# Two-layer block: cross-attention, self-attention, second cross-attention, top-two expert feed-forward

A Trainium2 kernel in raw Bass, and a series of changes to it. Each change is traced through the code, then its result is given.

The kernel runs two batches of 512 tokens through cross-attention, a 16-head self-attention, a second cross-attention and a feed-forward of one main net and two chosen experts. Each of the five engines has its own instruction stream in a `block` function: the tensor engine fills eight PSUM banks, the scalar and vector engines read them, the Pool engine computes powers and scales the values, and the sync engine issues the DMAs. Self-attention is a loop of 32 quads of four score tiles each, rotating over five score banks and 16 `ex` slots, and batch 0's later stages are placed between the quads. The feed-forward is 24 units, each a `hidden` matmul, a Gelu and a `project` that accumulates into `bank[ACC_BANK[b]]`, and batch 1's later stages are placed between the units. Every order between engines comes from counting semaphores, and PSUM banks and several SBUF buffers are reused as those counts allow.

## The inputs

The reference program's inputs, by name, type and shape:

~~~text
x: float32 [2, 512, 128]
ctx_1024: float32 [2, 32, 128]
mask_BxS2_bf0: bool [2, 32]
L0_xattn_Wq: float32 [128, 128]
L0_xattn_bq: float32 [128]
L0_xattn_Wk: float32 [128, 128]
L0_xattn_bk: float32 [128]
L0_ffn_Wq: float32 [128, 128]
L0_ffn_Wk: float32 [128, 128]
L0_ffn_Wv: float32 [128, 128]
L0_ffn_Wo: float32 [128, 128]
L0_ffn_Wff: float32 [128, 128]
L1_xattn_W: float32 [128, 128]
L1_xattn_b: float32 [128]
L1_xattn_D: float32 [1, 128]
L1_ffn_alpha: float32 []
L1_ffn_w_gate: float32 [128, 8]
L1_ffn_b_gate: float32 [8]
L1_ffn_W1m: float32 [128, 512]
L1_ffn_b1m: float32 [512]
L1_ffn_W2m: float32 [512, 128]
L1_ffn_b2m: float32 [128]
L1_ffn_W1e: float32 [8, 128, 512]
L1_ffn_b1e: float32 [8, 512]
L1_ffn_W2e: float32 [8, 512, 128]
L1_ffn_b2e: float32 [8, 128]
~~~

## The kernel

This version passes the check below.

~~~python
from contextlib import ExitStack
import concourse.bass as bass
from concourse import mybir
ALU = mybir.AluOpType
ACT = mybir.ActivationFunctionType
F32 = mybir.dt.float32
BF16 = mybir.dt.bfloat16
U32 = mybir.dt.uint32
AX = mybir.AxisListType
P = 128
B, S, D = 2, 512, 128
T = S // P
KV = 32
HEADS, DH = 16, 8
G, J = 4, 4
E, H, C = 8, 512, 4
NETS = 3
LN_EPS = 1e-5
PARTS = 3
SLOTS = PARTS * PARTS - 1
ROWS = SLOTS * DH
PAIRS = [(0, 0), (0, 1), (1, 0), (1, 1), (0, 2), (1, 2), (2, 0), (2, 1)]
QK_SCALE = (-float(D) ** -0.5, 1.0)
SCORE_BANK = (0, 1, 2, 3, 7)
NSC = len(SCORE_BANK)
NE = 16
QUADS = B * G * T
PV_LAG = 2
WARM = (3, 2, 2, 6, 0, 8, 20)
WARM_TILES = 3
FIRST = dict(wkT=(0, 128), wq0=(128, 128), ctxT=(256, 64), bk=(320, 1), bq=(321, 1))
FIRST_N = 322
REST = dict(wq=(0, 128), wk=(128, 128), wv=(256, 128), wo=(384, 128), woT=(512, 128), wff=(640, 128),
            wxT=(768, 128), wg=(896, E), bx=(904, 1), dx=(905, 1), b1=(906, (E + 1) * C))
REST_N = 906 + (E + 1) * C
def block_kernel(nc, x, xt, ctx, first, rest, w1m, w1e, w2m, w2e, b2, row, mask, out):
    with ExitStack() as stack:
        def sb(name, shape, dt=F32):
            return stack.enter_context(nc.sbuf_tensor(name, shape, dt))
        def sem(name):
            return stack.enter_context(nc.semaphore(name))
        bank = [stack.enter_context(nc.psum_tensor(f"bank{i}", [P, 512], F32)) for i in range(8)]
        ident = sb("ident", [P, P])
        minus_half = sb("minus_half", [P, T])
        minus_one = sb("minus_one", [P, J])
        iota_u = sb("iota_u", [P, E], mybir.dt.int32)
        iota_f = sb("iota_f", [P, E])
        first_sb = sb("first_sb", [P, FIRST_N])
        rest_sb = sb("rest_sb", [P, REST_N])
        ctx_bd = sb("ctx_bd", [P, B, T, D])
        w1 = sb("w1", [P, (E + 1) * H])
        w2 = sb("w2", [P, (E + 1) * H])
        b2_sb = sb("b2_sb", [E + 1, D])
        row_sb = sb("row_sb", [P, E + 1])
        mask_sb = sb("mask_sb", [P, B * KV], mybir.dt.int32)
        mask_bias = sb("mask_bias", [P, B * KV])
        a_sb = sb("a_sb", [P, 2])
        bk_scaled = sb("bk_scaled", [P, 1])
        wq0m = sb("wq0m", [P, 1])
        wq0c = sb("wq0c", [P, D])
        warm_src = sb("warm_src", [P, S], BF16)
        w2_main = sb("w2_main", [P, H])
        wof = sb("wof", [P, 2 * D])
        key0 = sb("key0", [P, B * KV])
        fold = sb("fold", [P, 2 * B * KV])
        key2 = sb("key2", [P, B * KV])
        def fw(name):
            at, n = FIRST[name]
            return first_sb[:, at:at + n]
        def rw(name):
            at, n = REST[name]
            return rest_sb[:, at:at + n]
        xr = sb("xr", [P, B, T, D])
        xn = sb("xn", [P, B, T, D])
        xT = sb("xT", [P, B, S])
        x3T = xn[:].rearrange("p b t d -> p b (t d)")
        stats = sb("stats", [P, B, T, 6])
        mv = sb("mv", [P, B, T, 2])
        veps = sb("veps", [P, B, T])
        rstd = sb("rstd", [P, B, T])
        sm = sb("sm", [P, B, T, KV])
        smx = sb("smx", [P, B, T])
        pr = sb("pr", [P, B, T, KV])
        prT = sb("prT", [P, B, P])
        keyT = sb("keyT", [P, B, S])
        early = sb("early", [P, 2, B, 2, S])
        left = early[:, 0]
        w1s, w2s = early[:, 0], early[:, 1]
        parts = sb("parts", [P, B * 2 * PARTS * S], BF16)
        qkp = parts[:].rearrange("p (b c s) -> p b c s", b=B, c=2 * PARTS)
        hid = parts[:, 0:4 * 2 * S].bitcast(F32).rearrange("p (u s) -> p u s", u=4)
        qks = sb("qks", [B * ROWS, HEADS, 2, S], BF16)
        v = sb("v", [P, B, T, J, KV])
        vn = sb("vn", [P, G, T * J, KV])
        ex = sb("ex", [P, NE, S])
        neg_max = sb("neg_max", [P, QUADS * J])
        sums = sb("sums", [P, QUADS * J])
        rsum = sb("rsum", [P, QUADS * J])
        oT = parts[:, 4 * 2 * S:].bitcast(F32).rearrange("p (b s) -> p b s", b=B)
        sq = early[:, 1].rearrange("p b w (a d) -> p b (w a) d", d=D)
        ss = sb("ss", [P, B, T, 2])
        farg = sb("farg", [P, B, 2, T])
        fz = sb("fz", [P, B, T])
        gz = early[:, 0].rearrange("p b w (a d) -> p b (w a) d", d=D)[:, :, 0:T]
        xsum = sb("xsum", [P, B])
        logit = sb("logit", [P, B, E])
        lmax = sb("lmax", [P, B, 2])
        prob = sb("prob", [P, B, E])
        top = sb("top", [P, B, 8])
        top_i = sb("top_i", [P, B, 8], U32)
        top_f = sb("top_f", [P, B, 2])
        gate = sb("gate", [P, B, 4])
        coef = sb("coef", [P, B, E + 1])
        coef2 = sb("coef2", [P, B, E])
        coefT = sb("coefT", [E + 1, B, P])
        b1s = sb("b1s", [P, B, 2, C])
        res = xT[:].rearrange("p b (t d) -> p b t d", t=T)
        ld_first, ld_rest, ld_small = sem("ld_first"), sem("ld_rest"), sem("ld_small")
        ld_ctx, ld_w1, ld_w2, ld_b2 = sem("ld_ctx"), sem("ld_w1"), sem("ld_w2"), sem("ld_b2")
        ld_x = [sem(f"ld_x{b}") for b in range(B)]
        ld_xT = [sem(f"ld_xT{b}") for b in range(B)]
        rsum_done = sem("rsum_done")
        warm_zero, wq0c_done, main_scaled = sem("warm_zero"), sem("wq0c_done"), sem("main_scaled")
        st_out = sem("st_out")
        const_done = sem("const_done")
        bd_zero = sem("bd_zero")
        pool_step = sem("pool_step")
        v_step = sem("v_step")
        a_step = sem("a_step")
        keys_mm, key0_done, fold_mm, fold_done, key2_mm, key2_done, wof_mm, prep_done = (
            sem(n) for n in ("keys_mm", "key0_done", "fold_mm", "fold_done", "key2_mm", "key2_done",
                             "wof_mm", "prep_done"))
        KINDS = ("cross0", "self", "cross1", "ffn")
        var_done = {k: sem(f"var_{k}") for k in KINDS}
        rstd_done = {k: sem(f"rstd_{k}") for k in KINDS}
        xn_done = {k: sem(f"xn_{k}") for k in KINDS}
        xT_mm = {k: sem(f"xT_mm_{k}") for k in KINDS}
        xT_done = {k: sem(f"xT_{k}") for k in KINDS}
        CROSS = ("cross0", "cross1")
        sc_mm = {k: sem(f"sc_mm_{k}") for k in CROSS}
        shifted = {k: sem(f"shifted_{k}") for k in CROSS}
        expd = {k: sem(f"expd_{k}") for k in CROSS}
        pr_done = {k: sem(f"pr_{k}") for k in CROSS}
        prT_mm = {k: sem(f"prT_mm_{k}") for k in CROSS}
        prT_done = {k: sem(f"prT_{k}") for k in CROSS}
        av_mm = {k: sem(f"av_mm_{k}") for k in CROSS}
        x_done = {k: sem(f"x_{k}") for k in CROSS}
        key_mm, key_done = sem("key_mm"), sem("key_done")
        q_mm, k_mm, v_mm = sem("q_mm"), sem("k_mm"), sem("v_mm")
        p1_done, r1_done, p2_done, p3_done = (sem(n) for n in ("p1_done", "r1_done", "p2_done", "p3_done"))
        v_done = sem("v_done")
        stacked = [sem(f"stacked{b}") for b in range(B)]
        score_mm, max_done, exp_done, vn_done, pv_done = (
            sem(n) for n in ("score_mm", "max_done", "exp_done", "vn_done", "pv_done"))
        oT_done, z_mm, sq_done, farg_done, fz_done, gelu_done = (
            sem(n) for n in ("oT_done", "z_mm", "sq_done", "farg_done", "fz_done", "gelu_done"))
        logit_mm, logit_done, pexp_done, coef_done, coefT_mm, coefT_done, chosen = (
            sem(n) for n in ("logit_mm", "logit_done", "pexp_done", "coef_done", "coefT_mm",
                             "coefT_done", "chosen"))
        hid_mm, hid_done, hid_used, acc_mm, res_done = (
            sem(n) for n in ("hid_mm", "hid_done", "hid_used", "acc_mm", "res_done"))
        T_BANK = {"self": (0, 3), "cross1": (4, 5), "ffn": (4, 5)}
        S_BANK = {"cross0": (1, 4), "cross1": (4, 1)}
        O_BANK = {"cross0": (2, 5), "cross1": (6, 0)}
        Q_BANK, K_BANK, V_BANK = (1, 4), (2, 5), (6, 7)
        OT_BANK = (4, 5)
        Z_BANK = ((4, 6), (0, 1))
        KEY_BANK = (6, 0)
        GATE_BANK = (6, 1)
        H_BANK = (2, 3, 7)
        ACC_BANK = (4, 5)
        WARM_BANK = 3
        def tile_of(i):
            return i // (G * T * J), i // (T * J) % G, i // J % T, i % J
        block = stack.enter_context(nc.Block())
        @block.sync
        def _(sp):
            sp.dma_start(first_sb[:], first).then_inc(ld_first, 16)
            for b in range(B):
                sp.dma_start(xr[:, b], x[b].rearrange("(t p) d -> p t d", p=P)).then_inc(ld_x[b], 16)
                sp.dma_start(xT[:, b], xt[:, b]).then_inc(ld_xT[b], 16)
            sp.wait_ge(bd_zero, 1)
            for t in range(T):
                sp.dma_start(ctx_bd[KV * t:KV * t + KV, :, t, :],
                             ctx.rearrange("b k d -> k b d")).then_inc(ld_ctx, 16)
            sp.dma_start(rest_sb[:], rest).then_inc(ld_rest, 16)
            sp.dma_start(row_sb[:], row.broadcast_to([P, E + 1])).then_inc(ld_small, 16)
            sp.dma_start(mask_sb[:], mask.broadcast_to([P, B * KV])).then_inc(ld_small, 16)
            sp.dma_start(b2_sb[:], b2).then_inc(ld_b2, 16)
            part_done = (p1_done, p2_done, p3_done)
            for b in range(B):
                for n, (cq, ck) in enumerate(PAIRS):
                    sp.wait_ge(part_done[max(cq, ck)], 2 * b + 2)
                    step = PARTS + ck - cq
                    r = ROWS * b + DH * n
                    sp.dma_start(qks[r:r + DH], qkp[:, b, cq:PARTS + ck + 1:step]).then_inc(stacked[b], 16)
            sp.dma_start(w1[:, 0:H], w1m).then_inc(ld_w1, 16)
            sp.dma_start(w1[:, H:].rearrange("d (e h) -> d e h", e=E),
                         w1e.rearrange("e d h -> d e h")).then_inc(ld_w1, 16)
            sp.dma_start(w2[:, 0:H].rearrange("p (c d) -> p c d", c=C),
                         w2m.rearrange("(c p) d -> p c d", p=P)).then_inc(ld_w2, 16)
            sp.dma_start(w2[:, H:].rearrange("p (e d) -> p e d", e=E * C),
                         w2e.rearrange("e (c p) d -> p (e c) d", p=P)).then_inc(ld_w2, 16)
            for b in range(B):
                sp.wait_ge(res_done, b + 1)
                sp.dma_start(out[b].rearrange("(t p) d -> p t d", p=P), res[:, b]).then_inc(st_out, 16)
            sp.wait_ge(st_out, 16 * B)
        @block.gpsimd
        def _(pool):
            nc.gpsimd.memset(warm_src[:], 0.0).then_inc(warm_zero, 1)
            nc.gpsimd.memset(minus_half[:], -0.5)
            nc.gpsimd.memset(minus_one[:], -1.0)
            nc.gpsimd.memset(ident[:], 0.0).then_inc(pool_step, 1)
            nc.gpsimd.memset(ctx_bd[:], 0.0).then_inc(bd_zero, 1)
            pool.wait_ge(pool_step, 1)
            nc.gpsimd.affine_select(out=ident[:], in_=ident[:], compare_op=ALU.not_equal, fill=1.0, base=0,
                                    pattern=[[-1, P]], channel_multiplier=1).then_inc(const_done, 1)
            nc.gpsimd.iota(iota_u[:], pattern=[[1, E]], base=0, channel_multiplier=0).then_inc(const_done, 1)
            def rstd_of(kind, b):
                pool.wait_ge(var_done[kind], b + 1)
                nc.gpsimd.tensor_tensor(rstd[:, b], veps[:, b], minus_half[:], ALU.pow).then_inc(rstd_done[kind], 1)
            rstd_of("cross0", 0)
            rstd_of("cross0", 1)
            nc.gpsimd.memset(vn[:], 0.0).then_inc(const_done, 1)
            rstd_of("self", 0)
            rstd_of("self", 1)
            def norm_values(quad):
                b, g, kt, _ = tile_of(J * quad)
                if quad == 0:
                    pool.wait_ge(v_done, B)
                    pool.wait_ge(const_done, 3)
                if b:
                    pool.wait_ge(pv_done, quad - G * T + 1)
                a, z = J * quad, J * quad + J
                pool.wait_ge(exp_done, z)
                nc.gpsimd.tensor_tensor(rsum[:, a:z], sums[:, a:z], minus_one[:], ALU.pow).then_inc(rsum_done, 1)
                pool.wait_ge(rsum_done, quad + 1)
                nc.gpsimd.tensor_tensor(vn[:, g, J * kt:J * kt + J, DH * g:DH * g + DH],
                                        v[:, b, kt, :, DH * g:DH * g + DH],
                                        rsum[:, a:z].unsqueeze(2).broadcast_to([P, J, DH]),
                                        ALU.mult).then_inc(vn_done, 1)
            def norm_z(b):
                pool.wait_ge(farg_done, b + 1)
                nc.gpsimd.tensor_tensor(fz[:, b], farg[:, b, 1], minus_half[:], ALU.pow).then_inc(fz_done, 1)
            for quad in range(QUADS):
                norm_values(quad)
                if quad == 18:
                    norm_z(0)
                if quad == 20:
                    rstd_of("cross1", 0)
                if quad == 27:
                    rstd_of("ffn", 0)
            norm_z(1)
            rstd_of("cross1", 1)
            rstd_of("ffn", 1)
        @block.scalar
        def _(act):
            def copy_xT(kind, b):
                act.wait_ge(xT_mm[kind], b + 1)
                src = bank[T_BANK[kind][b]][:]
                if kind == "ffn":
                    nc.scalar.activation(x3T[:, b], src, ACT.Copy,
                                         accum_out=xsum[:, b:b + 1]).then_inc(xT_done[kind], 1)
                else:
                    nc.scalar.activation(xT[:, b], src, ACT.Copy).then_inc(xT_done[kind], 1)
            def cross_exp(kind, b):
                act.wait_ge(shifted[kind], b + 1)
                nc.scalar.activation(pr[:, b], sm[:, b], ACT.Exp).then_inc(expd[kind], 1)
            def cross_prT(kind, b):
                act.wait_ge(prT_mm[kind], b + 1)
                nc.scalar.activation(prT[:, b], bank[S_BANK[kind][b]][:, P:2 * P], ACT.Copy).then_inc(prT_done[kind], 1)
            def split(b):
                for which, ready, src in ((0, q_mm, Q_BANK), (1, k_mm, K_BANK)):
                    act.wait_ge(ready, b + 1)
                    nc.scalar.activation(qkp[:, b, PARTS * which], bank[src[b]][:], ACT.Copy,
                                         scale=QK_SCALE[which]).then_inc(p1_done, 1)
            def split_rest(b):
                for which in range(2):
                    act.wait_ge(r1_done, 2 * b + which + 1)
                    nc.scalar.activation(qkp[:, b, PARTS * which + 1], left[:, b, which], ACT.Copy).then_inc(p2_done, 1)
            def exps(quad):
                for i in range(J * quad, J * quad + J):
                    act.wait_ge(max_done, i + 1)
                    if i >= NE:
                        act.wait_ge(pv_done, (i - NE) // J + 1)
                    nc.scalar.activation(ex[:, i % NE], bank[SCORE_BANK[i % NSC]][:], ACT.Exp, bias=neg_max[:, i:i + 1],
                                         scale=-1.0, accum_out=sums[:, i:i + 1]).then_inc(exp_done, 1)
            def squares(b):
                act.wait_ge(z_mm, b + 1)
                for half in range(2):
                    nc.scalar.activation(sq[:, b, 4 * half:4 * half + 4].rearrange("p a d -> p (a d)"),
                                         bank[Z_BANK[b][half]][:], ACT.Square).then_inc(sq_done, 1)
            def gelu_z(b):
                act.wait_ge(fz_done, b + 1)
                for t in range(T):
                    at = (t % 2) * 2 * D + D
                    nc.scalar.activation(gz[:, b, t], bank[Z_BANK[b][t // 2]][:, at:at + D], ACT.Gelu,
                                         scale=fz[:, b, t:t + 1]).then_inc(gelu_done, 1)
            def relu_key(b):
                act.wait_ge(key_mm, b + 1)
                nc.scalar.activation(keyT[:, b], bank[KEY_BANK[b]][:], ACT.Relu, bias=rw("bx")).then_inc(key_done, 1)
            def gate_exp(b):
                act.wait_ge(logit_done, b + 1)
                nc.scalar.activation(prob[:, b], logit[:, b], ACT.Exp, bias=lmax[:, b, 0:1],
                                     accum_out=lmax[:, b, 1:2]).then_inc(pexp_done, 1)
            def copy_coefT(b):
                act.wait_ge(coefT_mm, b + 1)
                nc.scalar.activation(coefT[:, b], bank[GATE_BANK[b]][0:E + 1, P:2 * P], ACT.Copy).then_inc(coefT_done, 1)
            def hidden_gelu(u):
                b, net, c = u // (NETS * C), u // C % NETS, u % C
                act.wait_ge(hid_mm, u + 1)
                if u >= 4:
                    act.wait_ge(hid_used, u - 3)
                if net == 0:
                    bias = rw("b1")[:, c:c + 1]
                else:
                    act.wait_ge(chosen, b + 1)
                    bias = b1s[:, b, net - 1, c:c + 1]
                nc.scalar.activation(hid[:, u % 4], bank[H_BANK[u % 3]][:], ACT.Gelu_apprx_tanh,
                                     bias=bias).then_inc(hid_done, 1)
            act.wait_ge(ld_first, 16)
            nc.scalar.activation(bk_scaled[:], fw("bk"), ACT.Copy, scale=1.0 / 32.0).then_inc(a_step, 1)
            act.wait_ge(a_step, 1)
            act.wait_ge(keys_mm, 1)
            nc.scalar.activation(key0[:], bank[0][:, 0:B * KV], ACT.Identity, bias=bk_scaled[:, 0:1],
                                 scale=1.0 / 32.0).then_inc(key0_done, 1)
            act.wait_ge(fold_mm, 1)
            nc.scalar.activation(fold[:], bank[7][:, 0:2 * B * KV], ACT.Copy).then_inc(fold_done, 1)
            for b in range(B):
                cross_exp("cross0", b)
            for b in range(B):
                cross_prT("cross0", b)
            copy_xT("self", 0)
            split(0)
            copy_xT("self", 1)
            split_rest(0)
            split(1)
            split_rest(1)
            for b in range(B):
                act.wait_ge(v_mm, b + 1)
                nc.scalar.activation(v[:, b].rearrange("p t j c -> p (t j c)"), bank[V_BANK[b]][:], ACT.Copy).then_inc(v_done, 1)
            for quad in range(QUADS):
                exps(quad)
                if quad == 18:
                    squares(0)
                if quad == 19:
                    gelu_z(0)
                if quad == 22:
                    copy_xT("cross1", 0)
                if quad == 24:
                    relu_key(0)
                if quad == 25:
                    cross_exp("cross1", 0)
                if quad == 27:
                    cross_prT("cross1", 0)
                if quad == 30:
                    copy_xT("ffn", 0)
            gate_exp(0)
            hidden_gelu(0)
            squares(1)
            hidden_gelu(1)
            gelu_z(1)
            copy_coefT(0)
            for u in range(2, B * NETS * C):
                hidden_gelu(u)
                if u == 4:
                    copy_xT("cross1", 1)
                if u == 5:
                    relu_key(1)
                if u == 6:
                    cross_exp("cross1", 1)
                if u == 7:
                    cross_prT("cross1", 1)
                if u == 10:
                    copy_xT("ffn", 1)
                if u == 11:
                    gate_exp(1)
                if u == 14:
                    copy_coefT(1)
        @block.vector
        def _(dve):
            links = [0]
            def link(ins):
                links[0] += 1
                ins.then_inc(v_step, 1)
                dve.wait_ge(v_step, links[0])
            def layer_norm(kind, b):
                if kind == "cross0":
                    dve.wait_ge(ld_x[b], 16)
                for t in range(T):
                    last = nc.vector.bn_stats(stats[:, b, t], xr[:, b, t])
                link(last)
                for t in range(T):
                    last = nc.vector.bn_aggr(mv[:, b, t], stats[:, b, t])
                link(last)
                nc.vector.tensor_scalar(veps[:, b], mv[:, b, :, 1], LN_EPS, None, ALU.add).then_inc(var_done[kind], 1)
            def normalise(kind, b):
                dve.wait_ge(rstd_done[kind], b + 1)
                for t in range(T):
                    nc.vector.tensor_scalar(xn[:, b, t], xr[:, b, t], mv[:, b, t, 0:1], rstd[:, b, t:t + 1],
                                            ALU.subtract, ALU.mult).then_inc(xn_done[kind], 1)
            def softmax_in(kind, b):
                if kind == "cross0" and b == 0:
                    dve.wait_ge(fold_done, 1)
                bias = fold[:, B * KV + KV * b:B * KV + KV * b + KV] if kind == "cross0" else mask_bias[:, KV * b:KV * b + KV]
                dve.wait_ge(sc_mm[kind], b + 1)
                ps = bank[S_BANK[kind][b]][:, 0:T * KV].rearrange("p (t k) -> p t k", t=T)
                if kind == "cross0":
                    dve.wait_ge(rstd_done[kind], b + 1)
                    link(nc.vector.tensor_tensor(sm[:, b], ps, rstd[:, b].unsqueeze(2).broadcast_to([P, T, KV]), ALU.mult))
                    ps = sm[:, b]
                link(nc.vector.tensor_tensor(sm[:, b], ps, bias.unsqueeze(1).broadcast_to([P, T, KV]), ALU.add))
                link(nc.vector.tensor_reduce(smx[:, b], sm[:, b], AX.X, ALU.max))
                nc.vector.tensor_tensor(sm[:, b], sm[:, b], smx[:, b].unsqueeze(2).broadcast_to([P, T, KV]),
                                        ALU.subtract).then_inc(shifted[kind], 1)
            def softmax_out(kind, b):
                dve.wait_ge(expd[kind], b + 1)
                link(nc.vector.tensor_reduce(smx[:, b], pr[:, b], AX.X, ALU.add))
                link(nc.vector.reciprocal(smx[:, b], smx[:, b]))
                nc.vector.tensor_tensor(pr[:, b], pr[:, b], smx[:, b].unsqueeze(2).broadcast_to([P, T, KV]),
                                        ALU.mult).then_inc(pr_done[kind], 1)
            def cross_add(kind, b):
                dve.wait_ge(av_mm[kind], b + 1)
                xf = xr[:, b].rearrange("p t d -> p (t d)")
                nc.vector.tensor_tensor(xf, bank[O_BANK[kind][b]][:], xf, ALU.add).then_inc(x_done[kind], 1)
                dve.wait_ge(x_done[kind], b + 1)
            def centre_wq0():
                dve.wait_ge(ld_first, 16)
                link(nc.vector.tensor_reduce(wq0m[:], fw("wq0"), AX.X, ALU.add))
                link(nc.vector.tensor_scalar(wq0m[:], wq0m[:], 1.0 / D, None, ALU.mult))
                nc.vector.tensor_scalar(wq0c[:], fw("wq0"), wq0m[:, 0:1], None, ALU.subtract).then_inc(wq0c_done, 1)
            def prep_rest():
                dve.wait_ge(ld_rest, 16)
                dve.wait_ge(key2_mm, 1)
                link(nc.vector.tensor_scalar(key2[:], bank[5][:, 0:B * KV], rw("bx"), 0.0, ALU.add, ALU.max))
                nc.vector.tensor_scalar(key2[:], key2[:], rw("dx"), None, ALU.mult).then_inc(key2_done, 1)
                nc.vector.tensor_copy(wof[:, 0:D], rw("wo"))
                dve.wait_ge(wof_mm, 1)
                nc.vector.tensor_copy(wof[:, D:], bank[6][:, 0:D]).then_inc(prep_done, 1)
                dve.wait_ge(ld_small, 32)
                nc.vector.tensor_scalar(mask_bias[:], mask_sb[:], -1e30, None, ALU.mult)
                link(nc.vector.tensor_scalar(a_sb[:, 0:1], row_sb[:, E:E + 1], 0.1, 1.0, ALU.max, ALU.min))
                nc.vector.tensor_scalar(a_sb[:, 1:2], a_sb[:, 0:1], -1.0, 1.0, ALU.mult, ALU.add)
                dve.wait_ge(const_done, 3)
                link(nc.vector.tensor_copy(iota_f[:], iota_u[:]))
            def split(b):
                for which, src in ((0, Q_BANK), (1, K_BANK)):
                    dve.wait_ge(p1_done, 2 * b + which + 1)
                    nc.vector.scalar_tensor_tensor(left[:, b, which], bank[src[b]][:], QK_SCALE[which],
                                                   qkp[:, b, PARTS * which], ALU.mult, ALU.subtract).then_inc(r1_done, 1)
                for which in range(2):
                    dve.wait_ge(p2_done, 2 * b + which + 1)
                    nc.vector.tensor_tensor(qkp[:, b, PARTS * which + 2], left[:, b, which],
                                            qkp[:, b, PARTS * which + 1], ALU.subtract).then_inc(p3_done, 1)
            def score_max(quad):
                for i in range(J * quad, J * quad + J):
                    dve.wait_ge(score_mm, i + 1)
                    nc.vector.tensor_reduce(neg_max[:, i:i + 1], bank[SCORE_BANK[i % NSC]][:], AX.X, ALU.min).then_inc(max_done, 1)
            def copy_oT(b):
                dve.wait_ge(pv_done, (b + 1) * G * T)
                nc.vector.tensor_copy(oT[:, b], bank[OT_BANK[b]][:]).then_inc(oT_done, 1)
            def norms(b):
                dve.wait_ge(sq_done, 2 * b + 2)
                link(nc.vector.tensor_reduce(ss[:, b].rearrange("p t c -> p (t c)"), sq[:, b], AX.X, ALU.add))
                link(nc.vector.tensor_scalar(farg[:, b, 0], ss[:, b, :, 0], 1e-24, 1e-24, ALU.max, ALU.mult))
                nc.vector.scalar_tensor_tensor(farg[:, b, 1], farg[:, b, 0], 1e-37, ss[:, b, :, 1],
                                               ALU.max, ALU.max).then_inc(farg_done, 1)
            def self_add(b):
                dve.wait_ge(gelu_done, T * (b + 1))
                xf = xr[:, b].rearrange("p t d -> p (t d)")
                link(nc.vector.tensor_tensor(xf, xf, gz[:, b].rearrange("p t d -> p (t d)"), ALU.add))
            def gating(b):
                dve.wait_ge(logit_mm, b + 1)
                link(nc.vector.scalar_tensor_tensor(logit[:, b], bank[GATE_BANK[b]][:, 0:E], 1.0 / S, row_sb[:, 0:E],
                                                    ALU.mult, ALU.add))
                nc.vector.tensor_reduce(lmax[:, b, 0:1], logit[:, b], AX.X, ALU.max, negate=True).then_inc(logit_done, 1)
                dve.wait_ge(pexp_done, b + 1)
                link(nc.vector.reciprocal(gate[:, b, 0:1], lmax[:, b, 1:2]))
                link(nc.vector.tensor_scalar(prob[:, b], prob[:, b], gate[:, b, 0:1], None, ALU.mult))
                link(nc.vector.max(top[:, b], prob[:, b]))
                link(nc.vector.max_index(top_i[:, b], top[:, b], prob[:, b]))
                nc.vector.tensor_copy(top_f[:, b], top_i[:, b, 0:2])
                link(nc.vector.tensor_tensor(gate[:, b, 1:2], top[:, b, 0:1], top[:, b, 1:2], ALU.add))
                link(nc.vector.reciprocal(gate[:, b, 1:2], gate[:, b, 1:2]))
                link(nc.vector.tensor_scalar(gate[:, b, 2:4], top[:, b, 0:2], gate[:, b, 1:2], a_sb[:, 1:2],
                                             ALU.mult, ALU.mult))
                nc.vector.tensor_copy(coef[:, b, 0:1], a_sb[:, 0:1])
                nc.vector.tensor_scalar(coef[:, b, 1:], iota_f[:], top_f[:, b, 0:1], gate[:, b, 2:3],
                                        ALU.is_equal, ALU.mult)
                link(nc.vector.tensor_scalar(coef2[:, b], iota_f[:], top_f[:, b, 1:2], gate[:, b, 3:4],
                                             ALU.is_equal, ALU.mult))
                nc.vector.tensor_tensor(coef[:, b, 1:], coef[:, b, 1:], coef2[:, b], ALU.add).then_inc(coef_done, 1)
                if b == 0:
                    dve.wait_ge(ld_w1, 32)
                    dve.wait_ge(ld_w2, 32)
                for k in range(2):
                    e = dve.value_load(top_i[0:1, b, k:k + 1], min_val=0, max_val=E - 1)
                    nc.vector.tensor_copy(w1s[:, b, k], w1[:, bass.ds(e * H + H, H)])
                    nc.vector.tensor_scalar(w2s[:, b, k], w2[:, bass.ds(e * H + H, H)], gate[:, b, 2 + k:3 + k], None,
                                            ALU.mult)
                    last = nc.vector.tensor_copy(b1s[:, b, k], rest_sb[:, bass.ds(e * C + REST["b1"][0] + C, C)])
                last.then_inc(chosen, 1)
            def result(b):
                dve.wait_ge(acc_mm, b + 1)
                nc.vector.tensor_tensor(res[:, b].rearrange("p t d -> p (t d)"), bank[ACC_BANK[b]][:],
                                        xr[:, b].rearrange("p t d -> p (t d)"), ALU.add).then_inc(res_done, 1)
            centre_wq0()
            for b in range(B):
                layer_norm("cross0", b)
            for b in range(B):
                softmax_in("cross0", b)
            for b in range(B):
                softmax_out("cross0", b)
            prep_rest()
            cross_add("cross0", 0)
            layer_norm("self", 0)
            cross_add("cross0", 1)
            normalise("self", 0)
            layer_norm("self", 1)
            normalise("self", 1)
            for b in range(B):
                split(b)
            for quad in range(QUADS):
                score_max(quad)
                if quad == 12:
                    dve.wait_ge(ld_w2, 32)
                    nc.vector.tensor_scalar(w2_main[:], w2[:, 0:H], a_sb[:, 0:1], None, ALU.mult).then_inc(main_scaled, 1)
                if quad == 17:
                    copy_oT(0)
                if quad == 19:
                    norms(0)
                if quad == 21:
                    self_add(0)
                    layer_norm("cross1", 0)
                if quad == 22:
                    normalise("cross1", 0)
                if quad == 25:
                    softmax_in("cross1", 0)
                if quad == 26:
                    softmax_out("cross1", 0)
                if quad == 28:
                    cross_add("cross1", 0)
                    layer_norm("ffn", 0)
                if quad == 29:
                    normalise("ffn", 0)
            gating(0)
            copy_oT(1)
            norms(1)
            self_add(1)
            layer_norm("cross1", 1)
            normalise("cross1", 1)
            softmax_in("cross1", 1)
            softmax_out("cross1", 1)
            cross_add("cross1", 1)
            layer_norm("ffn", 1)
            normalise("ffn", 1)
            gating(1)
            result(0)
            result(1)
        @block.tensor
        def _(pe):
            def transposes(kind, b):
                dst = bank[T_BANK[kind][b]]
                for t in range(T):
                    pe.wait_ge(xn_done[kind], T * b + t + 1)
                    last = pe.transpose(dst[:, P * t:P * t + P], xn[:, b, t], ident[:])
                last.then_inc(xT_mm[kind], 1)
            def cross_scores(kind, b):
                src, key = (xT, fold) if kind == "cross0" else (keyT, key2)
                if kind == "cross0":
                    pe.wait_ge(ld_xT[b], 16)
                    pe.wait_ge(fold_done, 1)
                else:
                    pe.wait_ge(key_done, b + 1)
                for t in range(T):
                    last = pe.matmul(bank[S_BANK[kind][b]][:, KV * t:KV * t + KV], src[:, b, P * t:P * t + P],
                                     key[:, KV * b:KV * b + KV], start=True, stop=True)
                last.then_inc(sc_mm[kind], 1)
            def cross_prT(kind, b):
                pe.wait_ge(pr_done[kind], b + 1)
                pe.transpose(bank[S_BANK[kind][b]][:, P:2 * P], pr[:, b].rearrange("p t k -> p (t k)"),
                             ident[:]).then_inc(prT_mm[kind], 1)
            def cross_av(kind, b):
                pe.wait_ge(prT_done[kind], b + 1)
                pe.matmul(bank[O_BANK[kind][b]][:], prT[:, b], ctx_bd[:, b].rearrange("p t d -> p (t d)"),
                          start=True, stop=True).then_inc(av_mm[kind], 1)
            def warm(n):
                for _ in range(n):
                    pe.matmul(bank[WARM_BANK][:], warm_src[:, 0:P], warm_src[:], start=True, stop=True)
            pe.wait_ge(warm_zero, 1)
            warm(WARM[0])
            pe.wait_ge(ld_first, 16)
            pe.matmul(bank[0][:, 0:B * KV], fw("wkT"), fw("ctxT"), start=True, stop=True).then_inc(keys_mm, 1)
            warm(WARM[1])
            pe.wait_ge(key0_done, 1)
            pe.wait_ge(wq0c_done, 1)
            pe.matmul(bank[7][:, 0:B * KV], wq0c[:], key0[:], start=True, stop=True)
            pe.matmul(bank[7][:, B * KV:2 * B * KV], fw("bq").broadcast_to([P, P]), key0[:],
                      start=True, stop=True).then_inc(fold_mm, 1)
            warm(WARM[2])
            for b in range(B):
                cross_scores("cross0", b)
            warm(WARM[3])
            pe.wait_ge(ld_rest, 16)
            pe.matmul(bank[5][:, 0:B * KV], rw("wxT"), fw("ctxT"), start=True, stop=True).then_inc(key2_mm, 1)
            pe.matmul(bank[6][:, 0:D], rw("woT"), rw("wff"), start=True, stop=True).then_inc(wof_mm, 1)
            pe.wait_ge(const_done, 1)
            for b in range(B):
                cross_prT("cross0", b)
            warm(WARM[4])
            pe.wait_ge(ld_ctx, 16 * T)
            for b in range(B):
                if b:
                    pe.wait_ge(key2_done, 1)
                cross_av("cross0", b)
            warm(WARM[5])
            def project_qk(b):
                pe.wait_ge(xT_done["self"], b + 1)
                pe.matmul(bank[Q_BANK[b]][:], rw("wq"), xT[:, b], start=True, stop=True).then_inc(q_mm, 1)
                pe.matmul(bank[K_BANK[b]][:], rw("wk"), xT[:, b], start=True, stop=True).then_inc(k_mm, 1)
            transposes("self", 0)
            project_qk(0)
            transposes("self", 1)
            project_qk(1)
            pe.wait_ge(prep_done, 1)
            for b in range(B):
                for t in range(T):
                    last = pe.matmul(bank[V_BANK[b]][:, D * t:D * t + D], xT[:, b, P * t:P * t + P], rw("wv"),
                                     start=True, stop=True)
                last.then_inc(v_mm, 1)
            warm(WARM[6])
            def scores(quad):
                for i in range(J * quad, J * quad + J):
                    b, g, kt, j = tile_of(i)
                    h = J * j + g
                    if i % (G * T * J) == 0:
                        if b == 0:
                            pe.wait_ge(r1_done, 2 * B)
                        pe.wait_ge(stacked[b], 16 * SLOTS)
                    if i == NSC - 1:
                        pe.wait_ge(v_done, B)
                    if i >= NSC:
                        pe.wait_ge(exp_done, i - NSC + 1)
                    if j < WARM_TILES:
                        pe.matmul(bank[SCORE_BANK[i % NSC]][:], warm_src[:, 0:P], warm_src[:], start=True, stop=True)
                    pe.matmul(bank[SCORE_BANK[i % NSC]][:], qks[ROWS * b:ROWS * b + ROWS, h, 1, P * kt:P * kt + P],
                              qks[ROWS * b:ROWS * b + ROWS, h, 0],
                              start=True, stop=True).then_inc(score_mm, 1)
            def values(quad):
                b, g, kt, _ = tile_of(J * quad)
                pe.wait_ge(vn_done, quad + 1)
                for j in range(J):
                    i = J * quad + j
                    last = pe.matmul(bank[OT_BANK[b]][32 * j:32 * j + 32, :], vn[:, g, J * kt + j], ex[:, i % NE],
                                     start=(g == 0 and kt == 0), stop=(g == G - 1 and kt == T - 1),
                                     skip_group_check=True)
                last.then_inc(pv_done, 1)
            def combine(b):
                pe.wait_ge(oT_done, b + 1)
                if b:
                    pe.wait_ge(exp_done, QUADS * J)
                for t in range(T):
                    at = (t % 2) * 2 * D
                    last = pe.matmul(bank[Z_BANK[b][t // 2]][:, at:at + 2 * D], oT[:, b, P * t:P * t + P], wof[:],
                                     start=True, stop=True)
                last.then_inc(z_mm, 1)
            def keys(b):
                pe.wait_ge(xT_done["cross1"], b + 1)
                pe.matmul(bank[KEY_BANK[b]][:], rw("wxT"), xT[:, b], start=True, stop=True).then_inc(key_mm, 1)
            def gate_logits(b):
                pe.wait_ge(xT_done["ffn"], b + 1)
                pe.matmul(bank[GATE_BANK[b]][:, 0:E], xsum[:, b:b + 1].broadcast_to([P, P]), rw("wg"),
                          start=True, stop=True).then_inc(logit_mm, 1)
            def turn_coef(b):
                pe.wait_ge(coef_done, b + 1)
                pe.matmul(bank[GATE_BANK[b]][0:E + 1, P:2 * P], coef[:, b], ident[:, 0:1].broadcast_to([P, P]),
                          start=True, stop=True).then_inc(coefT_mm, 1)
            UN = B * NETS * C
            def hidden(u):
                b, net, c = u // (NETS * C), u // C % NETS, u % C
                if c == 0 and net == 1:
                    pe.wait_ge(chosen, b + 1)
                if c == 0 and net == 0:
                    pe.wait_ge(xT_done["ffn"], b + 1)
                if u == 0:
                    pe.wait_ge(ld_w1, 32)
                    pe.wait_ge(exp_done, QUADS * J)
                if u >= 3:
                    pe.wait_ge(hid_done, u - 2)
                w = w1[:, P * c:P * c + P] if net == 0 else w1s[:, b, net - 1, P * c:P * c + P]
                pe.matmul(bank[H_BANK[u % 3]][:], w, x3T[:, b], start=True, stop=True).then_inc(hid_mm, 1)
            def project(u):
                b, net, c = u // (NETS * C), u // C % NETS, u % C
                acc = bank[ACC_BANK[b]]
                pe.wait_ge(hid_done, u + 1)
                if u == 0:
                    pe.wait_ge(main_scaled, 1)
                w = w2_main if net == 0 else w2s[:, b, net - 1]
                for t in range(T):
                    last = pe.matmul(acc[:, D * t:D * t + D], hid[:, u % 4, P * t:P * t + P],
                                     w[:, D * c:D * c + D], start=(net == 0 and c == 0 and t == 0), stop=False,
                                     skip_group_check=True)
                last.then_inc(hid_used, 1)
                if net == NETS - 1 and c == C - 1:
                    if b == 0:
                        pe.wait_ge(ld_b2, 16)
                    pe.wait_ge(coefT_done, b + 1)
                    for t in range(T):
                        last = pe.matmul(acc[:, D * t:D * t + D], coefT[:, b], b2_sb[:], start=False, stop=(t == T - 1),
                                         skip_group_check=True)
                    last.then_inc(acc_mm, 1)
            def feed(u):
                if u < UN:
                    hidden(u)
                if u:
                    project(u - 1)
            for quad in range(QUADS):
                scores(quad)
                if quad >= PV_LAG:
                    values(quad - PV_LAG)
                if quad == 18:
                    combine(0)
                if quad == 23:
                    transposes("cross1", 0)
                if quad == 24:
                    keys(0)
                if quad == 25:
                    cross_scores("cross1", 0)
                if quad == 27:
                    cross_prT("cross1", 0)
                if quad == 28:
                    cross_av("cross1", 0)
                if quad == 30:
                    transposes("ffn", 0)
            values(QUADS - 2)
            gate_logits(0)
            feed(0)
            values(QUADS - 1)
            combine(1)
            feed(1)
            turn_coef(0)
            for u in range(2, UN + 1):
                feed(u)
                if u == 4:
                    transposes("cross1", 1)
                if u == 5:
                    keys(1)
                if u == 6:
                    cross_scores("cross1", 1)
                if u == 7:
                    cross_prT("cross1", 1)
                    cross_av("cross1", 1)
                if u == 10:
                    transposes("ffn", 1)
                    gate_logits(1)
                if u == 14:
                    turn_coef(1)
def kernel(**inputs):
    import numpy as np
    import concourse.bacc as bacc
    from concourse.bass_utils import run_bass_kernel_spmd
    a = {k: np.asarray(val) for k, val in inputs.items()}
    col = lambda n: a[n].reshape(-1, 1)
    by_row = lambda w: w.reshape(D, HEADS, DH).transpose(0, 2, 1).reshape(D, D)
    b1 = np.concatenate([a["L1_ffn_b1m"].reshape(1, H), a["L1_ffn_b1e"]]).reshape(E + 1, C, P)
    mask = np.zeros((B * KV, 4), np.uint8)
    mask[:, 0] = a["mask_BxS2_bf0"].reshape(B * KV).view(np.uint8)
    host = dict(
        x=a["x"],
        xt=a["x"].transpose(2, 0, 1),
        ctx=a["ctx_1024"],
        first=np.concatenate([a["L0_xattn_Wk"].T, a["L0_xattn_Wq"], a["ctx_1024"].reshape(B * KV, D).T,
                              col("L0_xattn_bk"), col("L0_xattn_bq")], axis=1),
        rest=np.concatenate([by_row(a["L0_ffn_Wq"]), by_row(a["L0_ffn_Wk"]), a["L0_ffn_Wv"], a["L0_ffn_Wo"], a["L0_ffn_Wo"].T,
                             a["L0_ffn_Wff"], a["L1_xattn_W"].T, a["L1_ffn_w_gate"], col("L1_xattn_b"),
                             col("L1_xattn_D"), b1.transpose(2, 0, 1).reshape(P, (E + 1) * C)], axis=1),
        w1m=a["L1_ffn_W1m"],
        w1e=a["L1_ffn_W1e"],
        w2m=a["L1_ffn_W2m"],
        w2e=a["L1_ffn_W2e"],
        b2=np.concatenate([a["L1_ffn_b2m"].reshape(1, D), a["L1_ffn_b2e"]]),
        row=np.concatenate([a["L1_ffn_b_gate"].reshape(1, E), a["L1_ffn_alpha"].reshape(1, 1)], axis=1),
        mask=mask.reshape(1, 4 * B * KV).view(np.int32),
    )
    nc = bacc.Bacc("TRN2", target_bir_lowering=False, num_devices=1)
    arrays, args = {}, []
    for name, arr in host.items():
        arr = np.ascontiguousarray(arr)
        arrays[f"in_{name}"] = arr
        args.append(nc.dram_tensor(f"in_{name}", arr.shape, mybir.dt.from_np(arr.dtype), kind="ExternalInput").ap())
    args.append(nc.dram_tensor("out_0", (B, S, D), F32, kind="ExternalOutput").ap())
    block_kernel(nc, *args)
    r = run_bass_kernel_spmd(nc, [arrays], core_ids=[0])
    return r.results[0]["out_0"]
~~~

## The check

Each version is built for the chip and then run in the instruction-level simulator with its race detector on. The run must end, and the outputs must be finite and agree with the reference within bounds. A version can fail by a data race (a PSUM bank conflict among them), a semaphore race, a deadlock, NaN or inf, wrong values, a read of memory that it has not written, or a refusal by the build. The simulator fills memory that was never written with NaN and refuses most reads of bytes that still belong to an earlier tile.

## Change 1, to the kernel above

~~~diff
--- before.py
+++ after.py
@@ -55,6 +55,7 @@
         mask_sb = sb("mask_sb", [P, B * KV], mybir.dt.int32)
         mask_bias = sb("mask_bias", [P, B * KV])
         a_sb = sb("a_sb", [P, 2])
+        xrr = sb("xrr", [P, S], mybir.dt.float32r)
         bk_scaled = sb("bk_scaled", [P, 1])
         wq0m = sb("wq0m", [P, 1])
         wq0c = sb("wq0c", [P, D])
@@ -357,6 +358,8 @@
                     copy_xT("ffn", 0)
             gate_exp(0)
             hidden_gelu(0)
+            act.wait_ge(pv_done, B * G * T)
+            nc.scalar.activation(oT[:, 1], bank[OT_BANK[1]][:], ACT.Copy).then_inc(oT_done, 1)
             squares(1)
             hidden_gelu(1)
             gelu_z(1)
@@ -373,7 +376,6 @@
                     cross_prT("cross1", 1)
                 if u == 10:
                     copy_xT("ffn", 1)
-                if u == 11:
                     gate_exp(1)
                 if u == 14:
                     copy_coefT(1)
@@ -495,13 +497,13 @@
                     dve.wait_ge(ld_w2, 32)
                 for k in range(2):
                     e = dve.value_load(top_i[0:1, b, k:k + 1], min_val=0, max_val=E - 1)
-                    nc.vector.tensor_copy(w1s[:, b, k], w1[:, bass.ds(e * H + H, H)])
+                    nc.vector.tensor_copy(w1s[:, b, k].bitcast(mybir.dt.float32r), w1[:, bass.ds(e * H + H, H)])
                     nc.vector.tensor_scalar(w2s[:, b, k], w2[:, bass.ds(e * H + H, H)], gate[:, b, 2 + k:3 + k], None,
                                             ALU.mult)
                     last = nc.vector.tensor_copy(b1s[:, b, k], rest_sb[:, bass.ds(e * C + REST["b1"][0] + C, C)])
                 last.then_inc(chosen, 1)
             def result(b):
-                dve.wait_ge(acc_mm, b + 1)
+                dve.wait_ge(hid_used, (b + 1) * NETS * C)
                 nc.vector.tensor_tensor(res[:, b].rearrange("p t d -> p (t d)"), bank[ACC_BANK[b]][:],
                                         xr[:, b].rearrange("p t d -> p (t d)"), ALU.add).then_inc(res_done, 1)
             centre_wq0()
@@ -526,7 +528,8 @@
                     dve.wait_ge(ld_w2, 32)
                     nc.vector.tensor_scalar(w2_main[:], w2[:, 0:H], a_sb[:, 0:1], None, ALU.mult).then_inc(main_scaled, 1)
                 if quad == 17:
-                    copy_oT(0)
+                    dve.wait_ge(pv_done, G * T)
+                    nc.vector.tensor_copy(oT[:, 0], bank[OT_BANK[0]][:]).then_inc(oT_done, 1)
                 if quad == 19:
                     norms(0)
                 if quad == 21:
@@ -544,7 +547,6 @@
                 if quad == 29:
                     normalise("ffn", 0)
             gating(0)
-            copy_oT(1)
             norms(1)
             self_add(1)
             layer_norm("cross1", 1)
@@ -696,19 +698,18 @@
                 if u == 0:
                     pe.wait_ge(main_scaled, 1)
                 w = w2_main if net == 0 else w2s[:, b, net - 1]
-                for t in range(T):
-                    last = pe.matmul(acc[:, D * t:D * t + D], hid[:, u % 4, P * t:P * t + P],
-                                     w[:, D * c:D * c + D], start=(net == 0 and c == 0 and t == 0), stop=False,
-                                     skip_group_check=True)
-                last.then_inc(hid_used, 1)
-                if net == NETS - 1 and c == C - 1:
+                if net == NETS - 1 and c == 0:
                     if b == 0:
                         pe.wait_ge(ld_b2, 16)
                     pe.wait_ge(coefT_done, b + 1)
                     for t in range(T):
-                        last = pe.matmul(acc[:, D * t:D * t + D], coefT[:, b], b2_sb[:], start=False, stop=(t == T - 1),
-                                         skip_group_check=True)
-                    last.then_inc(acc_mm, 1)
+                        pe.matmul(acc[:, D * t:D * t + D], coefT[:, b], b2_sb[:], start=False, stop=False,
+                                  skip_group_check=True)
+                for t in range(T):
+                    last = pe.matmul(acc[:, D * t:D * t + D], hid[:, u % 4, P * t:P * t + P],
+                                     w[:, D * c:D * c + D], start=(net == 0 and c == 0 and t == 0),
+                                     stop=(net == NETS - 1 and c == C - 1 and t == T - 1), skip_group_check=True)
+                last.then_inc(hid_used, 1)
             def feed(u):
                 if u < UN:
                     hidden(u)
~~~

The change moves the oT[:, 1] copy to the scalar engine, runs gate_exp(1) one unit earlier, writes w1s as float32r, issues the b2_sb matmuls earlier in project, and makes result wait on hid_used. Two things are to be checked: whether hid_used at (b + 1) * NETS * C follows every matmul into ACC_BANK[b], and whether the scalar engine's new pv_done wait can be met before combine(1) needs oT_done.

In the new `project`, the four `b2_sb` matmuls for batch 0 go out at unit 8, ahead of that unit's own. Units 9 to 11 follow, and the last matmul of unit 11 carries the twelfth `hid_used` increment. The Trainium skill, page "TensorE: Matmul & The Clock Gate", states that matmuls complete in program order, so 12 = (0 + 1) * 3 * 4 follows every write into bank 4. Unit 23 closes bank 5 likewise at 24. The earlier `coefT_done` waits are met: `turn_coef(b)` and `copy_coefT(b)` stand before units 2 and 15.

On the tensor engine `gate_logits(0)` and `feed(0)` precede `values(QUADS - 1)`, so `gate_exp(0)` and `hidden_gelu(0)` finish and the scalar engine reaches its wait. `values(QUADS - 1)` needs `vn_done` 32, which rests on `exp_done` 128, already counted. It raises `pv_done` to 32; the scalar copy makes `oT_done` 2, and `combine(1)` proceeds.

`gate_exp(1)` follows `copy_xT("ffn", 1)`, which releases `gate_logits(1)` after `feed(10)`; `gating(1)` needs no later unit to raise `logit_done`. The float32r view of `w1s` covers the same bytes, which `hidden` still reads as F32.

Verdict: it passes the check.

Result: the version passed the check.

## Change 2, to the kernel above

~~~diff
--- before.py
+++ after.py
@@ -244,11 +244,11 @@
                 nc.gpsimd.tensor_tensor(fz[:, b], farg[:, b, 1], minus_half[:], ALU.pow).then_inc(fz_done, 1)
             for quad in range(QUADS):
                 norm_values(quad)
-                if quad == 18:
+                if quad == 19:
                     norm_z(0)
-                if quad == 20:
+                if quad == 21:
                     rstd_of("cross1", 0)
-                if quad == 27:
+                if quad == 29:
                     rstd_of("ffn", 0)
             norm_z(1)
             rstd_of("cross1", 1)
@@ -343,11 +343,11 @@
                 exps(quad)
                 if quad == 18:
                     squares(0)
-                if quad == 19:
+                if quad == 20:
                     gelu_z(0)
                 if quad == 22:
                     copy_xT("cross1", 0)
-                if quad == 24:
+                if quad == 23:
                     relu_key(0)
                 if quad == 25:
                     cross_exp("cross1", 0)
@@ -357,23 +357,23 @@
                     copy_xT("ffn", 0)
             gate_exp(0)
             hidden_gelu(0)
+            hidden_gelu(1)
             squares(1)
-            hidden_gelu(1)
+            hidden_gelu(2)
             gelu_z(1)
             copy_coefT(0)
-            for u in range(2, B * NETS * C):
+            for u in range(3, B * NETS * C):
                 hidden_gelu(u)
-                if u == 4:
+                if u == 6:
                     copy_xT("cross1", 1)
-                if u == 5:
+                if u == 7:
                     relu_key(1)
-                if u == 6:
+                if u == 8:
                     cross_exp("cross1", 1)
-                if u == 7:
+                if u == 9:
                     cross_prT("cross1", 1)
-                if u == 10:
+                if u == 11:
                     copy_xT("ffn", 1)
-                if u == 11:
                     gate_exp(1)
                 if u == 14:
                     copy_coefT(1)
@@ -554,8 +554,8 @@
             cross_add("cross1", 1)
             layer_norm("ffn", 1)
             normalise("ffn", 1)
+            result(0)
             gating(1)
-            result(0)
             result(1)
         @block.tensor
         def _(pe):
@@ -732,25 +732,27 @@
                     cross_av("cross1", 0)
                 if quad == 30:
                     transposes("ffn", 0)
+                if quad == 31:
+                    gate_logits(0)
+            feed(0)
             values(QUADS - 2)
-            gate_logits(0)
-            feed(0)
+            feed(1)
             values(QUADS - 1)
+            feed(2)
             combine(1)
-            feed(1)
             turn_coef(0)
-            for u in range(2, UN + 1):
+            for u in range(3, UN + 1):
                 feed(u)
-                if u == 4:
+                if u == 6:
                     transposes("cross1", 1)
-                if u == 5:
+                if u == 7:
                     keys(1)
-                if u == 6:
+                if u == 8:
                     cross_scores("cross1", 1)
-                if u == 7:
+                if u == 9:
                     cross_prT("cross1", 1)
                     cross_av("cross1", 1)
-                if u == 10:
+                if u == 11:
                     transposes("ffn", 1)
                     gate_logits(1)
                 if u == 14:
~~~

The change shifts several calls to other quads and units on three engines, starts feed before the last values calls, and puts result(0) ahead of gating(1). Two things are to be checked: whether exp_done can reach QUADS * J for feed(0) before values(QUADS - 2) is issued, and whether acc_mm can reach 1 for result(0) while gate_exp(1) still waits on logit_done from gating(1).

`feed(0)` now comes straight after quad 31, when `values(29)` has been issued. `hidden(0)` waits for `exp_done` 128. For i = 124 to 127 `exps(31)` waits for `pv_done` (i - 16) // 4 + 1 = 28, which `values(27)` gives, and for `max_done` up to 128, which rests on `scores(31)` ahead of `feed(0)`. So 128 is reached without `values(QUADS - 2)`. `combine(1)` now stands behind `feed(2)`, whose `project(1)` needs `hid_done` 2; `hidden_gelu(0)` and `hidden_gelu(1)` give it ahead of `squares(1)`. The quad moves also close: `relu_key(0)` after `exps(23)` needs `keys(0)`, which stands behind `scores(24)` and its wait for `exp_done` 95 of the 96 counted; `normalise("ffn", 0)` needs the Pool's `norm_values(29)`, hence `exp_done` 120, and `score_max(29)` stands before it on the vector engine.

`acc_mm` reaches 1 in `project(11)`, inside `feed(12)`. Ahead of it `hidden(12)` needs `xT_done["ffn"]` 2 and `hid_done` 10, and `project(11)` needs `hid_done` 12 and `coefT_done` 1. On the scalar engine `copy_coefT(0)`, `hidden_gelu(11)` and `copy_xT("ffn", 1)` all stand before `gate_exp(1)`. Therefore `acc_mm` rises while `gate_exp(1)` waits. `result(0)` then finishes, and `gating(1)` raises `logit_done` to 2.

Verdict: it passes the check.

Result: the version passed the check.

## Change 3, to the kernel above

~~~diff
--- before.py
+++ after.py
@@ -343,7 +343,7 @@
                 exps(quad)
                 if quad == 18:
                     squares(0)
-                if quad == 19:
+                if quad == 20:
                     gelu_z(0)
                 if quad == 22:
                     copy_xT("cross1", 0)
~~~

The change moves gelu_z(0) on the scalar engine from after exps(19) to after exps(20). Two things are to be checked: whether exps(20) can finish without anything that waits on gelu_done, self_add(0) included, and whether the banks in Z_BANK[0] keep the output of combine(0) until the later gelu_z(0) has read them.

`exps(20)` handles i = 80 to 83 and waits for `max_done` up to 84 and for `pv_done` (83 - 16) // 4 + 1 = 17. `values(16)`, issued in quad 18, gives the 17. On the vector engine `score_max(20)` follows `norms(0)`, which needs `squares(0)` after `exps(18)`; `self_add(0)` comes only after `score_max(21)`. `scores(20)` needs `exp_done` 79. Nothing in this list waits on `gelu_done`. After `exps(20)`, `gelu_z(0)` needs `fz_done` 1, which the Pool raises after `norm_values(18)`. `scores(21)` needs `exp_done` 83 of the 84 counted, so the vector engine gets to `self_add(0)`.

`Z_BANK[0]` is banks 4 and 6. After `combine(0)` and until quad 23 the tensor engine writes score banks 0, 1, 2, 3, 7 and, through `values`, bank 5. Bank 4 is next written by `transposes("cross1", 0)`, which waits on `xn_done` from `normalise("cross1", 0)`; that stands behind `self_add(0)` and its wait for `gelu_done` 4. Bank 6 is next written by `keys(0)`, which waits for `copy_xT("cross1", 0)` of those transposes. Both banks hold until all four reads are complete.

Verdict: it passes the check.

Result: the version passed the check.

## Change 4, to the kernel above

~~~diff
--- before.py
+++ after.py
@@ -501,7 +501,7 @@
                     last = nc.vector.tensor_copy(b1s[:, b, k], rest_sb[:, bass.ds(e * C + REST["b1"][0] + C, C)])
                 last.then_inc(chosen, 1)
             def result(b):
-                dve.wait_ge(acc_mm, b + 1)
+                dve.wait_ge(hid_used, (b + 1) * NETS * C)
                 nc.vector.tensor_tensor(res[:, b].rearrange("p t d -> p (t d)"), bank[ACC_BANK[b]][:],
                                         xr[:, b].rearrange("p t d -> p (t d)"), ALU.add).then_inc(res_done, 1)
             centre_wq0()
~~~

The change makes result wait for hid_used to reach (b + 1) * NETS * C in place of acc_mm reaching b + 1. Two things are to be checked: whether that hid_used count is reached only after every matmul into bank[ACC_BANK[b]], those with coefT and b2_sb included, and whether the tensor engine has no write to that bank in flight while result reads it.

In `project` the line `last.then_inc(hid_used, 1)` stands after the four `hid` matmuls and before the `if net == NETS - 1 and c == C - 1:` block. For batch 0 the block runs at unit 11. That unit's fourth `hid` matmul raises `hid_used` to 12, and (0 + 1) * 3 * 4 is 12. The four matmuls of `coefT[:, b]` with `b2_sb` into bank 4 stand after it, the last of them incrementing `acc_mm`. The new count is complete four writes too early.

`result(0)` reads all 512 columns of bank 4 on 128 partitions after that wait. The vector engine's earlier waits do not help: `gating(1)` follows `gate_logits(1)` and `gate_exp(1)`, both tied to work ahead of `project(11)`. So nothing orders the `b2_sb` matmuls before the vector engine's read. The Trainium skill, page "PSUM — Partial Sum Buffer", says that two engines on one bank and quadrant at once raise a collision error and can return wrong data.

The read may also miss the bias term. `result(1)` has the same gap on bank 5 at 24, but `result(0)` comes first.

Verdict: it fails with a data race.

Result: the version failed with a data race.

~~~text
PsumBankConflict: PSUM bank conflict (core 0): DVE READ(bank4) and the earlier PE WRITE(bank4) both use PSUM bank 4, partitions 0-31, and nothing orders them: the earlier instruction is PE instruction #536 and engine DVE is only synchronized with PE instructions through #532. Two engines may not access one 2048-byte PSUM bank within the same 32-partition quadrant at the same time, reads included and whether or not their bytes overlap (here partitions 0-127 on PE and 0-127 on DVE): the bank is one single-ported RAM per partition and the hardware does not arbitrate. On trn2 the NEFF runs to completion and NRT reports TRAINIUM_NC_ERROR_TYPE_PSUM_COLLISION (NRT_EXEC_COMPLETED_WITH_ERR, code 1004), a colliding read can return corrupted data and a colliding Activation or DVE write is mostly dropped; measured for every pairing of a PE write, an Activation read or write and a DVE read or write in one block, clean across quadrants and across banks. Order the two with a semaphore wait, or put them on different banks. (neuron-cc's scheduler fences such pairs, in a pass concourse does not run; Tile serializes the accesses to each PSUM bank.)
[cut]
~~~
